# A change to a kernel

A Trainium2 kernel in raw Bass for eight cores. Each change is traced through the code before it is run; then its result is given, and at the end why.

## The inputs

From the reference program:

~~~python
kernel_name = 'mk_sandwich_d1_jaxref_1024_7beb0c'
def setup_inputs(seed: int = 0):
    np.random.seed(seed)
    _w = jnp.asarray
    def _L0_attn_setup():
        import jax, jax.numpy as jnp
        import numpy as np
        NUM_HEADS = 16
        HEAD_DIM = 64
        DIM = NUM_HEADS * HEAD_DIM
        SCALE = HEAD_DIM ** (-0.25)
        key = jax.random.key(seed)
        ks = jax.random.split(key, 6)
        B, L = (2, 2048)
        s = DIM ** (-0.5)
        return {'x': jax.random.normal(ks[0], (B, L, DIM), dtype=jnp.float32), 'Wq': jax.random.normal(ks[1], (DIM, DIM), dtype=jnp.float32) * s, 'Wk': jax.random.normal(ks[2], (DIM, DIM), dtype=jnp.float32) * s, 'Wv': jax.random.normal(ks[3], (DIM, DIM), dtype=jnp.float32) * s, 'Wo': jax.random.normal(ks[4], (DIM, DIM), dtype=jnp.float32) * s, 'bo': jnp.zeros((DIM,), dtype=jnp.float32)}
    _L0_attn_in = _L0_attn_setup()
    def _L0_ffn_setup():
        import jax, jax.numpy as jnp
        import numpy as np
        D_IN, D_HID = (1024, 4096)
        def _ternary(key, shape):
            return jax.random.randint(key, shape, -1, 2).astype(jnp.float32)
        def _tlin(x, w, s):
            return jnp.einsum('bsi,oi->bso', x, w) * s
        key = jax.random.key(seed)
        ks = jax.random.split(key, 12)
        inv = lambda fan: 1.0 / np.sqrt(fan).astype(np.float32)
        return {'x': jax.random.normal(ks[0], (4, 2048, D_IN), dtype=jnp.float32), 'w1_w': _ternary(ks[1], (D_HID, D_IN)), 'w1_s': jax.random.uniform(ks[2], (D_HID,), dtype=jnp.float32) * inv(D_IN), 'w2_w': _ternary(ks[3], (D_HID, D_IN)), 'w2_s': jax.random.uniform(ks[4], (D_HID,), dtype=jnp.float32) * inv(D_IN), 'h1_w': _ternary(ks[5], (D_HID, D_HID)), 'h1_s': jax.random.uniform(ks[6], (D_HID,), dtype=jnp.float32) * inv(D_HID), 'h2_w': _ternary(ks[7], (D_HID, D_HID)), 'h2_s': jax.random.uniform(ks[8], (D_HID,), dtype=jnp.float32) * inv(D_HID), 'w3_w': _ternary(ks[9], (D_IN, D_HID)), 'w3_s': jax.random.uniform(ks[10], (D_IN,), dtype=jnp.float32) * inv(D_HID)}
    _L0_ffn_in = _L0_ffn_setup()
    _d = {
        "L0_attn_x": _L0_attn_in["x"],
        "L0_attn_Wq": _L0_attn_in["Wq"],
        "L0_attn_Wk": _L0_attn_in["Wk"],
        "L0_attn_Wv": _L0_attn_in["Wv"],
        "L0_attn_Wo": _L0_attn_in["Wo"],
        "L0_attn_bo": _L0_attn_in["bo"],
        "L0_ffn_w1_w": _L0_ffn_in["w1_w"],
        "L0_ffn_w1_s": _L0_ffn_in["w1_s"],
        "L0_ffn_w2_w": _L0_ffn_in["w2_w"],
        "L0_ffn_w2_s": _L0_ffn_in["w2_s"],
        "L0_ffn_h1_w": _L0_ffn_in["h1_w"],
        "L0_ffn_h1_s": _L0_ffn_in["h1_s"],
        "L0_ffn_h2_w": _L0_ffn_in["h2_w"],
        "L0_ffn_h2_s": _L0_ffn_in["h2_s"],
        "L0_ffn_w3_w": _L0_ffn_in["w3_w"],
        "L0_ffn_w3_s": _L0_ffn_in["w3_s"],
    }
    _x0 = _d["L0_attn_x"]
    _d["L0_attn_x"] = jax.random.normal(jax.random.fold_in(jax.random.key(seed), 1), (8, 4096, 1024), dtype=_x0.dtype)
    del _x0
    return _d
~~~

## The kernel

This version passes the check below. Parts that the changes do not touch are left out, as marked.

~~~python
import contextlib
import numpy as np
import concourse.bass as bass
import concourse.mybir as mybir
from concourse.bass_utils import run_bass_kernel_spmd
F32 = mybir.dt.float32
BF16 = mybir.dt.bfloat16
I32 = mybir.dt.int32
AF = mybir.ActivationFunctionType
ALU = mybir.AluOpType
EPS = 1e-5
T, D, HID, NHP = 4096, 1024, 4096, 8
DC = D // 128
HC = HID // 128
NU = T // 128
NB = T // 512
NP = NB * NHP
BPP = 16
NK = NP * BPP
NSLOT = 5
def make_order():
    base = []
    def group(key, n):
        base.append(("mm", key, n))
    def point(*what):
        base.append(("at",) + what)
    for u in range(4):
        base.append(("T", u))
    for g in range(NB):
        todo = [("K", 0, g)] + [("V", 0, 4 * g + i) for i in range(4)]
        if g == 0:
            todo.append(("Q", 0, 0))
        for i, key in enumerate(todo):
            group(key, DC)
            if g + 1 < NB and i < 4:
                base.append(("T", 4 * (g + 1) + i))
    late = [("Q", hp, g) for g in (2, 3, 4, 5) for hp in range(NHP)]
    early = [("Q", hp, g) for g in (1, 6, 7) for hp in range(NHP)]
    for key in [("K", 1, g) for g in range(6)]:
        group(key, DC)
    for hp in range(NHP):
        point("pair", hp)
        todo = []
        if hp < NHP - 1:
            todo += [("K", hp + 1, g) for g in range(0 if hp else 6, NB)] + [("Q", hp + 1, 0)]
        if hp < 3:
            todo += [("V", 1, c) for c in range(11 * hp, min(11 * hp + 11, NU))]
        else:
            n = 2 if hp < NHP - 1 else 16
            todo += early[2 * (hp - 3):2 * (hp - 3) + n]
        for key in todo:
            group(key, DC)
    for key in late[:8]:
        group(key, DC)
    late = late[8:]
    for b in range(NB + 1):
        def between(i):
            if b:
                group(("W", b - 1, i // 4, i % 4), HC)
            else:
                for key in late[3 * i:3 * i + 3]:
                    group(key, DC)
        if b < NB:
            point("z", b)
            for oh in range(2):
                for t in range(4):
                    group(("Z", b, oh, t), NHP)
            point("zst", b, 0)
            for i in range(8):
                between(i)
                if i in (2, 3, 4, 5):
                    group(("X", b, i - 2), 1)
                if i < 3:
                    point("zst", b, i + 1)
                if i < 4:
                    point("res", b, i)
                if 1 <= i < 5:
                    point("ln2", b, i - 1)
        else:
            for i in range(8):
                between(i)
            break
        if b:
            point("ln3", b - 1)
        for s in range(HC // 4 + 1):
            if s < HC // 4:
                for i in range(4):
                    group(("U", b, 4 * s + i), DC)
            if s:
                for i in range(4):
                    group(("G", b, 4 * s - 4 + i), DC)
                if b and s <= 4:
                    point("fin", b - 1, s - 1)
        for s in range(2):
            for oc in range(HC):
                group(("H", b, s, oc), HC)
    point("ln3", NB - 1)
    for t in range(4):
        point("fin", NB - 1, t)
    z_at, h_at, pair_at, p = {}, {}, [], 0
    for it in base:
        if it[0] == "mm":
            if it[1][0] == "H" and it[1][2:] == (0, 0):
                h_at[it[1][1]] = p
            p += it[2]
        elif it[:2] == ("at", "z"):
            z_at[it[2]] = p
        elif it[:2] == ("at", "pair"):
            pair_at.append(p)
    fall = []
    lead = 12
    for b in range(NB):
        gap = 16 if b else 10
        end = z_at[b] - lead * gap - 16
        if b == 0:
            to = [pair_at[0]] + [p + 3 * DC for p in pair_at[1:]] + [end]
            for hp in range(NHP):
                fall += [to[hp] + i * (to[hp + 1] - to[hp]) // BPP for i in range(BPP)]
        else:
            n = NHP * BPP - lead
            fall += [h_at[b - 1] + i * (end - h_at[b - 1]) // n for i in range(n)]
        fall += [end + i * gap for i in range(lead)]
    order, p, k = [], 0, 0
    due, after = [], []
    def bursts():
        nonlocal k
        while k < len(fall) and fall[k] <= p:
            order.append(("B", k))
            for a in after:
                order.append(("at", "scale", a))
            after.clear()
            if k >= BPP and k % BPP == 3:
                due.append(k // BPP - 1)
            k += 1
    for it in base:
# ... lines 136 to 143 left out
        for j in range(it[2]):
            n = len(order)
            if k < len(fall) and fall[k] <= p:
                if j > lo:
                    order.append(("mm", it[1], lo, j))
# ... lines 149 to 151 left out
        order.append(("mm", it[1], lo, it[2]))
    assert k == len(fall) and not due and not after
    return order
GROUP_LEN = {"K": DC, "Q": DC, "V": DC, "Z": NHP, "X": 1, "N": 1, "U": DC, "G": DC,
             "H": HC, "W": HC}
def build_program():
    ORDER = make_order()
    FX, EVN, kq, KQ = {}, {}, 0, {}
    n_act = n_dve = 0
    for it in ORDER:
        if it[0] == "mm" and it[3] == GROUP_LEN[it[1][0]]:
            key = it[1]
            FX[key] = len(FX)
            if key[0] in "KQVN":
                n_act += 1
                EVN[key] = n_act
                if key[0] in "KQ":
                    KQ[key] = kq
                    kq += 1
            else:
                n_dve += 1
                EVN[key] = n_dve
    BY_FX = {i: key for key, i in FX.items()}
    WB = {}
# ... lines 176 to 180 left out
    USES = {}
    SLABS = []
    def slab_of(key, j):
        kind = key[0]
        if kind == "Z":
            return key[1], "wo", key[2]
        if kind == "U":
            return key[1], "w1", key[2] // 4
        if kind == "G":
            return key[1], "w2", key[2] // 4
        if kind == "H":
            return key[1], ("h1", "h2")[key[2]], key[3]
        return key[1], "w3", key[2] * 4 + j // 8
    for it in ORDER:
        if it[0] == "mm" and it[1][0] in "ZUGHW":
            for j in range(it[2], it[3]):
                use = slab_of(it[1], j)
                if use not in USES:
                    USES[use] = len(SLABS)
                    SLABS.append(None)
                SLABS[USES[use]] = (use[1:], it[1], j)
    FIRST = {}
# ... lines 203 to 206 left out
    def keep_block(what):
        return WB[what] % 3 if what[0] not in ("wo", "w3") else 0
    def from_input(n):
        return SLABS[n][1][1] <= keep_block(SLABS[n][0])
    def kept(n):
        return SLABS[n][1][1] == keep_block(SLABS[n][0])
    def n_kept(n):
        return sum(kept(i) for i in range(n % NSLOT, n + 1, NSLOT))
    nc = bass.Bass("TRN2", target_bir_lowering=False)
    x_h = nc.dram_tensor("x", [T, D], F32, kind="ExternalInput").ap()
    wk_h = nc.dram_tensor("Wk", [128, NHP * D], F32, kind="ExternalInput").ap()
    wq_h = nc.dram_tensor("Wq", [128, NHP * D], F32, kind="ExternalInput").ap()
    wv_h = nc.dram_tensor("Wv", [2, 128, DC * 512], F32, kind="ExternalInput").ap()
    bo_h = nc.dram_tensor("bo", [D], F32, kind="ExternalInput").ap()
    w_h = {"wo": nc.dram_tensor("Wo", [2, 128, 4096], F32, kind="ExternalInput").ap()}
    for nm, n in (("w1", HC // 4), ("w2", HC // 4), ("h1", HC), ("h2", HC), ("w3", 8)):
        w_h[nm] = nc.dram_tensor(nm + "w", [n, 128, 4096], F32, kind="ExternalInput").ap()
    scl_h = {nm: nc.dram_tensor(nm + "s", [128, HC], F32, kind="ExternalInput").ap()
             for nm in ("w1", "w2", "h1", "h2")}
    w3s_h = nc.dram_tensor("w3s", [D], F32, kind="ExternalInput").ap()
    out_h = nc.dram_tensor("out", [T, D], F32, kind="ExternalOutput").ap()
    k_s = nc.dram_tensor("k_s", [NHP, 128, T], BF16, kind="Internal").ap()
    q_s = nc.dram_tensor("q_s", [NHP, 128, T], BF16, kind="Internal").ap()
    v_s = nc.dram_tensor("v_s", [NHP, 128, T], BF16, kind="Internal").ap()
    y_s = nc.dram_tensor("y_s", [T, D], F32, kind="Internal").ap()
    wb_s = nc.dram_tensor("wb_s", [len(WB), 128, 4096], BF16, kind="Internal").ap()
    with contextlib.ExitStack() as top:
        top.enter_context(nc.allow_low_precision(reason="bf16 matmul operand staging"))
        base = (nc.sbuf_base + 31) // 32 * 32
        top.enter_context(nc.sbuf_tensor("arena", [128, 207 * 512], BF16))
        def at(name, cols, dt, kb):
            return nc.alloc_sbuf_tensor_at(name, [128, cols], dt, offset=base + int(kb * 1024))
        def sem(name):
            return top.enter_context(nc.semaphore(name))
# ... lines 241 to 244 left out
        acc = at("acc", 1024, F32, 46)
        hi, lo = at("hi", 1024, BF16, 50), at("lo", 1024, BF16, 52)
        oS, rs = at("oS", 512, F32, 54), at("rs", 512, F32, 56)
        oT = at("oT", NHP * 512, BF16, 58)
        lnT = at("lnT", DC * 512, BF16, 66)
        HBa = at("HBa", HC * 512, BF16, 74)
        HBb = at("HBb", HC * 512, BF16, 106)
        ftm = at("ftm", 4 * D, F32, 106)
        zb = [at(f"zb{t}", D, F32, 122 + 4 * t) for t in range(4)]
        tmpg = [at(f"tmpg{i}", 2048, F32, 122 + 8 * i) for i in range(2)]
        slab = [at(f"slab{i}", 4096, BF16, 138 + 8 * i) for i in range(NSLOT)]
        stmp = [at(f"stmp{i}", 2048, BF16, 178 + 4 * i) for i in range(2)]
        htmp = [at(f"htmp{i}", 1024, F32, 178 + 4 * i) for i in range(2)]
        xy = [at(f"xy{i}", D, F32, 186 + 4 * i) for i in range(2)]
        bo_sb, s3b = at("bo_sb", D, F32, 194), at("s3b", D, F32, 198)
        lnT1 = [at(f"lnT1_{g}", DC * 512, BF16, 74 + 8 * g) for g in range(NB)]
        wk, wq = at("wk", NHP * D, BF16, 138), at("wq", NHP * D, BF16, 162)
        wv = at("wv", DC * 512, BF16, 154)
        xr = [at(f"xr{i}", D, F32, 4 * i) for i in range(8)]
        l2tm = [at("l2tm0", D, BF16, 178), at("l2tm1", D, BF16, 180)]
        kst = [at(f"kst{i}", 512, BF16, 182 + i) for i in range(4)]
        vst = [at("vst0", 2048, BF16, 66), at("vst1", 2048, BF16, 70)]
        scl = {nm: at(f"scl_{nm}", HC, F32, 202 + i / 8)
               for i, nm in enumerate(("w1", "w2", "h1", "h2"))}
        ident = at("ident", 128, BF16, 202.5)
        ones = at("ones", 64, BF16, 202.75)
        iden_i = at("iden_i", 128, I32, 203)
        cst = at("cst", 8, F32, 203.5)
        bst1 = at("bst1", 12, F32, 204)
        bstz = at("bstz", 12, F32, 204 + 1 / 16)
        bst2 = at("bst2", 12, F32, 204 + 2 / 16)
        bst3 = at("bst3", 12, F32, 204 + 3 / 16)
        mv1 = at("mv1", 8, F32, 204 + 4 / 16)
        rs1 = at("rs1", 8, F32, 204 + 5 / 16)
        mvz = at("mvz", 8, F32, 204 + 6 / 16)
# ... lines 280 to 284 left out
        PS = top.enter_context(nc.psum_tensor("PS", [128, 8 * 512], F32))
        def bank(i):
            return PS[:, i * 512:(i + 1) * 512]
        def bank16(i):
            return bank(i).bitcast(BF16)
        def gbank(key):
            return 6 + FX[key] % 2
        iota_done, consts_done = sem("iota_done"), sem("consts_done")
        x_ld = [sem(f"x_ld{i}") for i in range(8)]
        s1_st, s1_v, s1_a, s1_r, ln1_n = (sem("s1_st"), sem("s1_v"), sem("s1_a"), sem("s1_r"),
                                          sem("ln1_n"))
        t1_tr, t1_ev = sem("t1_tr"), sem("t1_ev")
        wk_ld = [sem("wk_ld0"), sem("wk_ld")]
        wq_ld = [sem("wq_ld0"), sem("wq_ld")]
        wv_ld = sem("wv_ld")
        slab_st = [sem(f"slab_st{i}") for i in range(NSLOT)]
        slab_ld = [sem(f"slab_ld{i}") for i in range(NSLOT)]
        g_mm, a_ev, d_ev, w_free = sem("g_mm"), sem("a_ev"), sem("d_ev"), sem("w_free")
        kst_st = [sem(f"kst_st{i}") for i in range(4)]
        vst_st = [sem(f"vst_st{i}") for i in range(2)]
        kv_ld = [sem(f"kv_ld{i}") for i in range(2)]
        s_mm, p_exp, p_sum, o_done, os_ev = (sem("s_mm"), sem("p_exp"), sem("p_sum"),
                                             sem("o_done"), sem("os_ev"))
        os_c = sem("os_c")
        hi_ev, lo_ev, rs_r, o_norm = sem("hi_ev"), sem("lo_ev"), sem("rs_r"), sem("o_norm")
        xy_ld = [sem(f"xy_ld{i}") for i in range(2)]
        xy_use = sem("xy_use")
        c_ld = sem("c_ld")
        z_st, z_v, z_a, z_r, z_n = (sem("z_st"), sem("z_v"), sem("z_a"), sem("z_r"), sem("z_n"))
        l2_st, l2_v, l2_a, l2_r, l2_n = (sem("l2_st"), sem("l2_v"), sem("l2_a"), sem("l2_r"),
                                         sem("l2_n"))
        l3_st, l3_v, l3_a, l3_r, l3_n = (sem("l3_st"), sem("l3_v"), sem("l3_a"), sem("l3_r"),
                                         sem("l3_n"))
        y_st = [sem(f"y_st{t}") for t in range(4)]
        silu_ev, gelu_ev, out_st = sem("silu_ev"), sem("gelu_ev"), sem("out_st")
        def drained(key):
            return (a_ev if key[0] in "KQVN" else d_ev), EVN[key]
        def done(key):
            return g_mm, FX[key] + 1
        def ends(it):
            return it[0] == "mm" and it[3] == GROUP_LEN[it[1][0]]
        def released(n):
            what, key, j = SLABS[n]
            if key[0] == "W" and j % 32 != 31:
                return w_free, key[1] * 6 + key[2] * 3 + j // 8 + 1
            return done(key)
        def x_use(b, t):
            return 8 * b - 4 + t if b else t
        def f_use(b, t):
            return (8 * b + 8 if b < NB - 1 else 8 * NB - 4) + t
        def sync_prog(e):
            for nm in ("w1", "w2", "h1", "h2"):
                e.dma_start(scl[nm][:, :], scl_h[nm]).then_inc(c_ld, 16)
            for u in range(8):
                e.dma_start(xr[u][:, :], x_h[u * 128:(u + 1) * 128, :]).then_inc(x_ld[u], 16)
            def load_pair(i):
                b, hp = divmod(i, NHP)
                if b == 0:
                    for r in range(2):
                        e.wait_ge(vst_st[r], 16 * 4 * (hp // 4 + 1))
                last = max(KQ["Q", hp, b], KQ["K", hp, NB - 1])
                for r in range(4):
                    e.wait_ge(kst_st[r], 16 * len(range(r, last + 1, 4)))
                if i >= 2:
                    e.wait_ge(o_done, i - 1)
                e.dma_start(kT[i % 2][:, :], k_s[hp]).then_inc(kv_ld[i % 2], 16)
                e.dma_start(qT[i % 2][:, :], q_s[hp][:, b * 512:(b + 1) * 512]) \
                    .then_inc(kv_ld[i % 2], 16)
                e.dma_start(vt[i % 2][:, :], v_s[hp]).then_inc(kv_ld[i % 2], 16)
            def load_x(b, t):
                m = x_use(b, t)
                u = 4 * b + t
                if m >= 2:
                    e.wait_ge(xy_use, m - 1)
                e.dma_start(xy[m % 2][:, :], x_h[u * 128:(u + 1) * 128, :]) \
                    .then_inc(xy_ld[m % 2], 16)
            def load_y(b, t):
                m = f_use(b, t)
                u = 4 * b + t
                e.wait_ge(y_st[t], 16 * (b + 1))
                e.wait_ge(xy_use, m - 1)
                e.dma_start(xy[m % 2][:, :], y_s[u * 128:(u + 1) * 128, :]) \
                    .then_inc(xy_ld[m % 2], 16)
            for it in ORDER:
                if it[0] == "T":
                    u = it[1] + 8
                    if u < NU:
                        e.wait_ge(ln1_n, u - 7)
                        e.dma_start(xr[u % 8][:, :], x_h[u * 128:(u + 1) * 128, :]) \
                            .then_inc(x_ld[u % 8], 16)
                    if u == NU + 7:
                        e.dma_start(bo_sb[:, :], bo_h[None, :].to_broadcast([128, D])) \
                            .then_inc(c_ld, 16)
                        e.dma_start(s3b[:, :], w3s_h[None, :].to_broadcast([128, D])) \
                            .then_inc(c_ld, 16)
                elif it[0] == "B":
                    i, s = divmod(it[1], BPP)
                    if i + 1 < NP and s == (11 if i + 1 < NHP else 1):
                        load_pair(i + 1)
                elif it[0] == "mm":
                    key = it[1]
                    if key[0] in "ZUGHW":
                        for j in range(it[2], it[3]):
                            n = USES[slab_of(key, j)]
                            if FIRST[n] == (key, j) and kept(n):
                                e.wait_ge(slab_ld[n % NSLOT], 16 * (n // NSLOT + 1))
                                e.dma_start(wb_s[WB[SLABS[n][0]]], slab[n % NSLOT][:, :]) \
                                    .then_inc(slab_st[n % NSLOT], 16)
                    if not ends(it):
                        continue
                    if key[0] in "KQ":
                        dst = (k_s if key[0] == "K" else q_s)[key[1]]
                        r = KQ[key] % 4
                        e.wait_ge(*drained(key))
                        e.dma_start(dst[:, key[2] * 512:(key[2] + 1) * 512], kst[r][:, :]) \
                            .then_inc(kst_st[r], 16)
                        if key == ("K", 1, 0):
                            load_pair(0)
                    elif key[0] == "V" and key[2] % 4 == 3:
                        half, c = key[1:]
                        e.wait_ge(*drained(key))
                        e.dma_start(
                            v_s[4 * half:4 * half + 4].rearrange("n p c -> p n c")
                            [:, :, (c - 3) * 128:(c + 1) * 128],
                            vst[c // 4 % 2][:, :].rearrange("p (n c) -> p n c", n=4)) \
                            .then_inc(vst_st[c // 4 % 2], 16)
                    elif key[0] == "Z" and key[2:] == (0, 0):
                        load_x(key[1], 0)
                        load_x(key[1], 1)
                    elif key[0] == "W" and key[2:] == (1, 1):
                        load_y(key[1], 0)
                        load_y(key[1], 1)
                elif it[:2] == ("at", "res"):
                    b, t = it[2:]
                    u = 4 * b + t
                    e.wait_ge(xy_use, x_use(b, t) + 1)
                    e.dma_start(y_s[u * 128:(u + 1) * 128, :], zb[t][:, :]).then_inc(y_st[t], 16)
                    if t < 2:
                        load_x(b, t + 2)
                elif it[:2] == ("at", "fin"):
                    b, t = it[2:]
                    u = 4 * b + t
                    e.wait_ge(xy_use, f_use(b, t) + 1)
                    e.dma_start(out_h[u * 128:(u + 1) * 128, :], ftm[:, t * D:(t + 1) * D]) \
                        .then_inc(out_st, 16)
                    if t < 2:
                        load_y(b, t + 2)
            e.wait_ge(out_st, 16 * NU)
        def gpsimd_prog(e):
            e.iota(iden_i[:, :], [[1, 128]], base=0, channel_multiplier=-1) \
                .then_inc(iota_done, 1)
            e.wait_ge(iota_done, 1)
            e.tensor_single_scalar(ident[:, :], iden_i[:, :], 0, ALU.is_equal) \
                .then_inc(consts_done, 1)
            e.memset(ones[:, :], 1.0).then_inc(consts_done, 1)
            e.memset(cst[:, 0:1], EPS).then_inc(consts_done, 1)
            e.dma_start(wk[:, 0:2 * D], wk_h[:, 0:2 * D]).then_inc(wk_ld[0], 16)
            e.dma_start(wv[:, :], wv_h[0]).then_inc(wv_ld, 16)
            e.dma_start(wq[:, 0:D], wq_h[:, 0:D]).then_inc(wq_ld[0], 16)
            e.wait_ge(ln1_n, NU - 6)
            e.dma_start(wk[:, 2 * D:], wk_h[:, 2 * D:]).then_inc(wk_ld[1], 16)
            e.dma_start(wq[:, D:], wq_h[:, D:]).then_inc(wq_ld[1], 16)
            e.wait_ge(*done(("V", 0, NU - 1)))
            e.dma_start(wv[:, :], wv_h[1]).then_inc(wv_ld, 16)
            for n in range(len(SLABS)):
                if n >= NSLOT:
                    e.wait_ge(*released(n - NSLOT))
                    if kept(n - NSLOT):
                        e.wait_ge(slab_st[n % NSLOT], 16 * n_kept(n - NSLOT))
                elif n < 2:
                    e.wait_ge(*done(("K", NHP - 1, NB - 1)))
                elif n == 2:
                    e.wait_ge(*done(("V", 1, NU - 1)))
                else:
                    e.wait_ge(*done(("Q", NHP - 1, 5)))
                what = SLABS[n][0]
                src = w_h[what[0]][what[1]] if from_input(n) else wb_s[WB[what]]
                e.dma_start(slab[n % NSLOT][:, :], src).then_inc(slab_ld[n % NSLOT], 16)
        def tensor_prog(e):
            def weights(key, j):
                n = USES[slab_of(key, j)]
                e.wait_ge(slab_ld[n % NSLOT], 16 * (n // NSLOT + 1))
                return slab[n % NSLOT]
            def group_mm(key, j):
                kind, i = key[0], FX[key]
                out = bank(6 + i % 2)
                last = GROUP_LEN[kind] - 1
                if j == 0 and i >= 2:
                    e.wait_ge(*drained(BY_FX[i - 2]))
                if kind in "KQ":
                    hp, g = key[1:]
                    if j == 0:
                        e.wait_ge(t1_ev, 4 * (g + 1))
                        e.wait_ge((wk_ld if kind == "K" else wq_ld)[hp >= (2 if kind == "K" else 1)],
                                  16)
                    w = wk if kind == "K" else wq
                    lhsT = w[:, hp * D + j * 128:hp * D + (j + 1) * 128]
                    rhs = lnT1[g][:, j * 512:(j + 1) * 512]
                elif kind == "V":
                    half, c = key[1:]
                    if j == 0:
                        e.wait_ge(t1_ev, 4 * (c // 4) + 4)
                        e.wait_ge(wv_ld, 16 * (half + 1))
                    o = j * 512 + c % 4 * 128
                    lhsT = lnT1[c // 4][:, o:o + 128]
                    rhs = wv[:, j * 512:(j + 1) * 512]
                elif kind == "Z":
                    b, oh, t = key[1:]
                    if j == 0 and oh == 0 and t == 0:
                        e.wait_ge(o_norm, NHP * (b + 1))
                    w = weights(key, j) if j == 0 else slab[USES[slab_of(key, j)] % NSLOT]
                    lhsT = oT[:, j * 512 + t * 128:j * 512 + t * 128 + 128]
                    rhs = w[:, j * 512:(j + 1) * 512]
                elif kind in "UG":
                    b, oc = key[1:]
                    if kind == "U" and j == 0 and oc == 0:
                        e.wait_ge(*drained(("X", b, 3)))
                    w = weights(key, j) if j == 0 else slab[USES[slab_of(key, j)] % NSLOT]
                    o = (oc % 4 * DC + j) * 128
                    lhsT, rhs = w[:, o:o + 128], lnT[:, j * 512:(j + 1) * 512]
                elif kind == "H":
                    b, s, oc = key[1:]
                    if oc == 0:
                        if s == 0:
                            e.wait_ge(*drained(("G", b, j)))
                        elif j % 2 == 0:
                            e.wait_ge(gelu_ev, HC * b + j // 2 + 1)
                    w = weights(key, j) if j == 0 else slab[USES[slab_of(key, j)] % NSLOT]
                    src = (HBa, HBb)[s]
                    lhsT, rhs = w[:, j * 128:(j + 1) * 128], src[:, j * 512:(j + 1) * 512]
                elif kind == "W":
                    b, half, t = key[1:]
                    if j == 0 and half == 0 and t == 0:
                        e.wait_ge(gelu_ev, HC * (b + 1))
                    w = weights(key, j) if j % 8 == 0 else slab[USES[slab_of(key, j)] % NSLOT]
                    lhsT = HBa[:, j * 512 + t * 128:j * 512 + t * 128 + 128]
                    rhs = w[:, j % 8 * 512:j % 8 * 512 + 512]
                elif kind == "X":
                    b, t = key[1:]
                    e.wait_ge(l2_n, 4 * b + t + 1)
                    for c in range(DC):
                        tr = e.transpose(bank16(6 + i % 2)[:, c * 128:(c + 1) * 128],
                                         l2tm[t % 2][:, c * 128:(c + 1) * 128], ident[:, :])
                    tr.then_inc(g_mm, 1)
                    return
                else:
                    e.wait_ge(lo_ev, key[1] + 1)
                    for part in range(2):
# ... lines 533 to 543 left out
            def burst(k):
# ... lines 545 to 548 left out
                if k < NK:
                    i, s = divmod(k, BPP)
                    if s == 0:
                        e.wait_ge(kv_ld[i % 2], 48 * (i // 2 + 1))
                    for c in range(2):
                        for m in range(2):
                            for h in range(2):
                                o = (2 * s + c) * 128 + 64 * m
                                mm = e.matmul(
                                    bank(2 * c + h)[64 * m:64 * m + 64, :],
                                    kT[i % 2][64 * h:64 * h + 64, o:o + 64],
                                    qT[i % 2][64 * h:64 * h + 64, :], start=True, stop=True)
                    mm.then_inc(s_mm, 1)
                if k:
                    i, s = divmod(k - 1, BPP)
                    if s == 0 and i:
                        e.wait_ge(os_ev, i)
                    for c in range(2):
                        for h in range(2):
                            for r in range(2):
                                o = (2 * s + c) * 128 + 64 * h
                                mm = e.matmul(
                                    bank(4 + r)[64 * h:64 * h + 64, :],
                                    vt[i % 2][64 * r:64 * r + 64, o:o + 64],
                                    pt[(k - 1) % 3][64 * r:64 * r + 64,
                                                    c * 1024 + h * 512:c * 1024 + h * 512 + 512],
                                    start=(s == 0 and c == 0), stop=(s == BPP - 1 and c == 1))
                    if s == BPP - 1:
                        mm.then_inc(o_done, 1)
            e.wait_ge(consts_done, 3)
            for it in ORDER:
                if it[0] == "T":
                    u = it[1]
                    e.wait_ge(ln1_n, u + 1)
                    if u >= 2:
                        e.wait_ge(t1_ev, u - 1)
                    for j in range(DC):
                        tr = e.transpose(bank16(u % 2)[:, j * 128:(j + 1) * 128],
                                         l2tm[u % 2][:, j * 128:(j + 1) * 128], ident[:, :])
# ... lines 588 to 593 left out
        def scalar_prog(e):
            def rstd(var, tmp, dst, a_sem, a_val, r_sem):
                e.activation(tmp, var, AF.Ln, bias=cst[:, 0:1]).then_inc(a_sem, 1)
                e.wait_ge(a_sem, a_val)
                e.activation(dst, tmp, AF.Exp, scale=-0.5).then_inc(r_sem, 1)
            def rstd_1(u):
                k = u % 4
                e.wait_ge(s1_v, u + 1)
                if u >= 4:
                    e.wait_ge(ln1_n, u - 3)
                rstd(mv1[:, 2 * k + 1:2 * k + 2], rs1[:, 2 * k:2 * k + 1],
                     rs1[:, 2 * k + 1:2 * k + 2], s1_a, u + 1, s1_r)
            def rstd_z(b, t):
                m = 4 * b + t
                e.wait_ge(z_v, m + 1)
                if b:
                    e.wait_ge(z_n, m - 3)
                rstd(mvz[:, 2 * t + 1:2 * t + 2], rsz[:, 2 * t:2 * t + 1],
                     rsz[:, 2 * t + 1:2 * t + 2], z_a, m + 1, z_r)
            def rstd_2(b, t):
                m = 4 * b + t
                e.wait_ge(l2_v, m + 1)
                if b:
                    e.wait_ge(l2_n, m - 3)
                rstd(mv2[:, 2 * t + 1:2 * t + 2], rs2[:, 2 * t:2 * t + 1],
                     rs2[:, 2 * t + 1:2 * t + 2], l2_a, m + 1, l2_r)
            def rstd_3(b):
                e.wait_ge(l3_v, 4 * (b + 1))
                if b:
                    e.wait_ge(l3_n, 4 * b)
                rstd(mv3[:, :].rearrange("p (t k) -> p t k", k=2)[:, :, 1], rs3[:, 0:4],
                     rs3[:, 4:8], l3_a, b + 1, l3_r)
            def silu(b, s):
                m = b * (HC // 4) + s
                e.wait_ge(*drained(("U", b, 4 * s + 3)))
                if s >= 2:
                    e.wait_ge(*drained(("G", b, 4 * s - 5)))
                if b == 0 and s == 1:
                    for r in range(4):
                        e.wait_ge(kst_st[r], 16 * len(range(r, len(KQ), 4)))
                e.activation(stmp[s % 2][:, :], tmpg[s % 2][:, :], AF.Silu).then_inc(silu_ev, 1)
            def gelu(b, s, oc):
                dst = (HBb, HBa)[s]
                e.wait_ge(*drained(("H", b, s, oc)))
                if s == 0 and oc == 1 and b:
                    e.wait_ge(out_st, 16 * 4 * b)
                if s == 1 and oc == 1:
                    e.wait_ge(*done(("H", b, 0, HC - 1)))
                e.activation(dst[:, (oc - 1) * 512:(oc + 1) * 512], htmp[oc // 2 % 2][:, :],
                             AF.Gelu).then_inc(gelu_ev, 1)
            e.wait_ge(consts_done, 3)
            rstd_1(0)
            rstd_1(1)
            late = None
            n_b = sum(1 for it in ORDER if it[0] == "B")
            for it in ORDER:
                if it[0] == "T":
                    u = it[1]
                    if u + 2 < NU:
                        rstd_1(u + 2)
                    e.wait_ge(t1_tr, u + 1)
# ... lines 655 to 658 left out
                elif it[0] == "B":
                    k = it[1]
                    if k < NK:
                        e.wait_ge(s_mm, k + 1)
                        if k >= 3:
                            e.wait_ge(p_sum, 2 * (k - 2))
                        e.activation(pt[k % 3][:, :], PS[:, 0:2048], AF.Exp,
                                     scale=0.125).then_inc(p_exp, 1)
                    if late:
                        gelu(*late)
                        late = None
                    n_b -= 1
                elif ends(it):
                    key = it[1]
                    if key[0] in "KQ":
                        m = KQ[key]
                        e.wait_ge(*done(key))
                        if m >= 4:
                            e.wait_ge(kst_st[m % 4], 16 * (m // 4))
                        e.copy(kst[m % 4][:, :], bank(gbank(key))).then_inc(a_ev, 1)
                    elif key[0] == "V":
                        half, c = key[1:]
                        m = half * 8 + c // 4
                        e.wait_ge(*done(key))
                        if m >= 2 and c % 4 == 0:
                            e.wait_ge(vst_st[m % 2], 16 * (m // 2))
# ... lines 685 to 690 left out
                    elif key[0] == "H" and key[3] % 2:
                        if late:
                            gelu(*late)
                        late = key[1:]
                        if n_b == 0 or key[3] == HC - 1:
                            gelu(*late)
                            late = None
                    elif key[0] == "N":
                        i = key[1]
                        e.wait_ge(*done(key))
                        if i:
                            e.wait_ge(o_norm, i)
# ... lines 703 to 711 left out
        def vector_prog(e):
            def stats(bst, src, mv, st_sem, n, v_sem):
                for k in range(2):
                    e.bn_stats(bst[:, 6 * k:6 * k + 6], src[:, k * 512:(k + 1) * 512]) \
                        .then_inc(st_sem, 1)
                e.wait_ge(st_sem, 2 * n + 2)
                e.bn_aggr(mv, bst[:, :].rearrange("p (k c) -> p k c", c=6)).then_inc(v_sem, 1)
            def normalize(dst, src, mean, rstd, done):
                e.tensor_scalar(dst, src, mean, rstd, ALU.subtract, ALU.mult).then_inc(done, 1)
            def stats_1(u):
                k = u % 4
                e.wait_ge(x_ld[u % 8], 16 * (u // 8 + 1))
                if u >= 4:
                    e.wait_ge(ln1_n, u - 3)
                if u:
                    e.wait_ge(s1_v, u)
                stats(bst1, xr[u % 8], mv1[:, 2 * k:2 * k + 2], s1_st, u, s1_v)
            def norm_1(u):
                k = u % 4
                e.wait_ge(s1_r, u + 1)
                if u >= 2:
                    e.wait_ge(t1_tr, u - 1)
                normalize(l2tm[u % 2][:, :], xr[u % 8][:, :], mv1[:, 2 * k:2 * k + 1],
                          rs1[:, 2 * k + 1:2 * k + 2], ln1_n)
            def sums(k, c):
                p = pt[k % 3]
                if k % BPP == 0:
                    if c == 0:
                        e.wait_ge(p_exp, k + 1)
                        if k:
                            e.wait_ge(lo_ev, k // BPP)
                        e.tensor_add(acc[:, :], p[:, 0:1024], p[:, 1024:2048]).then_inc(p_sum, 2)
                else:
                    e.wait_ge(p_exp, k + 1)
                    e.wait_ge(p_sum, 2 * k + c)
                    e.tensor_add(acc[:, :], acc[:, :], p[:, c * 1024:(c + 1) * 1024]) \
                        .then_inc(p_sum, 1)
            def o_out(i):
                e.wait_ge(o_done, i + 1)
                if i:
                    e.wait_ge(o_norm, i)
                e.tensor_copy(oS[:, :], bank(4)).then_inc(os_c, 1)
                e.wait_ge(os_c, i + 1)
                e.tensor_add(oS[:, :], oS[:, :], bank(5)).then_inc(os_ev, 1)
            def sum_hi(i):
                e.wait_ge(p_sum, 2 * BPP * (i + 1))
                if i:
                    e.wait_ge(*done(("N", i - 1)))
                e.tensor_copy(hi[:, :], acc[:, :]).then_inc(hi_ev, 1)
            def sum_lo(i):
                e.wait_ge(hi_ev, i + 1)
                e.tensor_sub(lo[:, :], acc[:, :], hi[:, :]).then_inc(lo_ev, 1)
            def drain(key):
                kind = key[0]
                src = bank(gbank(key))
                e.wait_ge(*done(key))
                if kind == "U":
                    b, oc = key[1:]
                    s = oc // 4
                    if oc % 4 == 0:
                        if s >= 2:
                            e.wait_ge(silu_ev, b * (HC // 4) + s - 1)
                        else:
                            for t in (2 * s, 2 * s + 1):
                                e.wait_ge(y_st[t], 16 * (b + 1))
                                e.wait_ge(l2_n, 4 * b + t + 1)
                    e.tensor_scalar(tmpg[s % 2][:, oc % 4 * 512:oc % 4 * 512 + 512], src,
                                    scl["w1"][:, oc:oc + 1], None, ALU.mult).then_inc(d_ev, 1)
                elif kind == "G":
                    b, oc = key[1:]
                    s = oc // 4
                    e.wait_ge(silu_ev, b * (HC // 4) + s + 1)
                    e.scalar_tensor_tensor(
                        HBa[:, oc * 512:(oc + 1) * 512], src, scl["w2"][:, oc:oc + 1],
                        stmp[s % 2][:, oc % 4 * 512:oc % 4 * 512 + 512],
                        ALU.mult, ALU.mult).then_inc(d_ev, 1)
                elif kind == "H":
                    b, s, oc = key[1:]
                    n = HC * b + s * (HC // 2) + oc // 2
                    if oc % 2 == 0:
                        if s or oc >= 4:
                            e.wait_ge(gelu_ev, n - 1)
                        elif oc < 4:
                            e.wait_ge(*drained(("G", b, HC - 1)))
                    e.tensor_scalar(htmp[oc // 2 % 2][:, oc % 2 * 512:oc % 2 * 512 + 512], src,
                                    scl[("h1", "h2")[s]][:, oc:oc + 1], None, ALU.mult) \
                        .then_inc(d_ev, 1)
                elif kind == "Z":
                    b, oh, t = key[1:]
                    e.tensor_add(zb[t][:, oh * 512:oh * 512 + 512], src,
                                 bo_sb[:, oh * 512:oh * 512 + 512]).then_inc(d_ev, 1)
                elif kind == "X":
                    b, t = key[1:]
                    dst = lnT[:, :].rearrange("p (j c) -> p j c", c=512) \
                        [:, :, t * 128:(t + 1) * 128]
                    e.tensor_copy(dst, bank16(gbank(key)).rearrange("p (j c) -> p j c", c=128)) \
                        .then_inc(d_ev, 1)
                elif kind == "W":
                    b, half, t = key[1:]
                    m = 4 * b + t
                    f = ftm[:, t * D:(t + 1) * D]
                    e.tensor_mul(f[:, half * 512:half * 512 + 512], src,
                                 s3b[:, half * 512:half * 512 + 512]).then_inc(d_ev, 1)
                    if half:
                        e.wait_ge(*drained(key))
                        if m:
                            e.wait_ge(l3_v, m)
# ... lines 819 to 821 left out
            def stats_z(b, t):
                m = 4 * b + t
                e.wait_ge(*drained(("Z", b, 1, t)))
                if m:
                    e.wait_ge(z_v, m)
                if b:
                    e.wait_ge(z_n, m - 3)
                stats(bstz, zb[t], mvz[:, 2 * t:2 * t + 2], z_st, m, z_v)
# ... lines 830 to 844 left out
            def norm_2(b, t):
                m = 4 * b + t
                e.wait_ge(l2_r, m + 1)
                if t >= 2:
                    e.wait_ge(*done(("X", b, t - 2)))
                normalize(l2tm[t % 2][:, :], zb[t][:, :], mv2[:, 2 * t:2 * t + 1],
                          rs2[:, 2 * t + 1:2 * t + 2], l2_n)
            def finish(b, t):
                m = 4 * b + t
                n = f_use(b, t)
                f = ftm[:, t * D:(t + 1) * D]
                e.wait_ge(l3_r, b + 1)
                normalize(f, f, mv3[:, 2 * t:2 * t + 1], rs3[:, 4 + t:5 + t], l3_n)
                e.wait_ge(l3_n, m + 1)
                e.wait_ge(xy_ld[n % 2], 16 * (n // 2 + 1))
                e.tensor_add(f, f, xy[n % 2][:, :]).then_inc(xy_use, 1)
            stats_1(0)
            stats_1(1)
            for u in range(NU):
                norm_1(u)
                if u + 2 < NU:
                    stats_1(u + 2)
            e.wait_ge(c_ld, 16 * 6)
            rest = None
            for it in ORDER:
                if it[0] == "B":
                    k = it[1]
                    if rest is not None:
                        sums(rest, 1)
                        rest = None
                    if k > NK + 1 or k == 0:
                        continue
                    i, s = divmod(k, BPP)
                    if s == 0:
                        o_out(i - 1)
                        sums(k - 1, 0)
                        sums(k - 1, 1)
                        sum_hi(i - 1)
                    else:
                        if s == 1 and i:
                            sum_lo(i - 1)
# ... lines 886 to 888 left out
                elif ends(it):
                    if it[1][0] not in "KQVN":
                        drain(it[1])
                    if rest is not None:
                        sums(rest, 1)
                        rest = None
                elif it[:2] == ("at", "scale"):
                    i = it[2]
                    b, hp = divmod(i, NHP)
                    e.wait_ge(rs_r, i + 1)
                    if b:
                        e.wait_ge(*done(("Z", b - 1, 1, 3)))
                    e.tensor_mul(oT[:, hp * 512:(hp + 1) * 512], oS[:, :],
                                 rs[:, :]).then_inc(o_norm, 1)
                elif it[:2] == ("at", "zst"):
# ... lines 904 to 918 left out
def _get_program():
    if not _prog_cache:
        _prog_cache[0] = build_program()
    return _prog_cache[0]
def kernel(**inputs):
    x = np.ascontiguousarray(np.asarray(inputs["L0_attn_x"], dtype=np.float32))
    B = x.shape[0]
    assert x.shape[1:] == (T, D)
    nc = _get_program()
    def arr(k):
        return np.ascontiguousarray(np.asarray(inputs[k], dtype=np.float32))
    def slabs(k, per):
        w = arr(k)
        No, Ni = w.shape
        w = w.reshape(No // (128 * per), per, 128, Ni // 128, 128)
        return np.ascontiguousarray(w.transpose(0, 4, 1, 3, 2)).reshape(
            No // (128 * per), 128, per * Ni)
    def cols(k):
        return np.ascontiguousarray(arr(k).reshape(-1, 128).T)
    def by_cols(k, width):
        w = arr(k).reshape(D // 128, 128, D // width, width)
        return w.transpose(2, 1, 0, 3)
    def by_pair(k):
        return np.ascontiguousarray(by_cols(k, 128).transpose(1, 0, 2, 3)).reshape(128, -1)
    def halves(k):
        return np.ascontiguousarray(by_cols(k, 512)).reshape(2, 128, -1)
# ... lines 945 to 959 left out
~~~

## The check

Each version is built for the chip and then run in the instruction-level simulator with its race detector on. The run must end, and the outputs must be finite and agree with the reference within bounds. A version can fail by a data race, a semaphore race, a deadlock, NaN or inf, wrong values, a read of memory that it has not written, or a refusal by the build. The simulator fills memory that was never written with NaN and refuses most reads of bytes that still belong to an earlier tile.

## Change 1, to the kernel above

~~~diff
--- before.py
+++ after.py
@@ -34,25 +34,28 @@
             group(key, DC)
             if g + 1 < NB and i < 4:
                 base.append(("T", 4 * (g + 1) + i))
-    late = [("Q", hp, g) for g in (2, 3, 4, 5) for hp in range(NHP)]
-    early = [("Q", hp, g) for g in (1, 6, 7) for hp in range(NHP)]
-    for key in [("K", 1, g) for g in range(6)]:
+    for key in [("K", 1, g) for g in range(NB)]:
         group(key, DC)
-    for hp in range(NHP):
-        point("pair", hp)
-        todo = []
-        if hp < NHP - 1:
-            todo += [("K", hp + 1, g) for g in range(0 if hp else 6, NB)] + [("Q", hp + 1, 0)]
-        if hp < 3:
-            todo += [("V", 1, c) for c in range(11 * hp, min(11 * hp + 11, NU))]
-        else:
-            n = 2 if hp < NHP - 1 else 16
-            todo += early[2 * (hp - 3):2 * (hp - 3) + n]
+    point("pair", 0)
+    v = [("V", 1, c) for c in range(NU)]
+    for hp in range(1, NHP):
+        if hp == 5:
+            point("pair", 1)
+        todo = [("Q", hp, 0)]
+        if hp > 1:
+            todo += [("K", hp, g) for g in range(NB)]
+        todo += v[:11] if hp > 1 else []
+        v = v[11:] if hp > 1 else v
         for key in todo:
             group(key, DC)
-    for key in late[:8]:
+    n_late = 39
+    late = [("Q", hp, g) for g in (1, 6, 7, 2, 3, 4, 5) for hp in range(NHP)]
+    for key in late[:-n_late]:
         group(key, DC)
-    late = late[8:]
+    late = late[-n_late:]
+    for key in late[:15]:
+        group(key, DC)
+    late = late[15:]
     for b in range(NB + 1):
         def between(i):
             if b:
@@ -113,9 +116,10 @@
         gap = 16 if b else 10
         end = z_at[b] - lead * gap - 16
         if b == 0:
-            to = [pair_at[0]] + [p + 3 * DC for p in pair_at[1:]] + [end]
-            for hp in range(NHP):
-                fall += [to[hp] + i * (to[hp + 1] - to[hp]) // BPP for i in range(BPP)]
+            n = 3 * BPP + 8
+            fall += [pair_at[0] + i * (pair_at[1] - pair_at[0]) // n for i in range(n)]
+            m = NHP * BPP - n
+            fall += [pair_at[1] + i * (end - pair_at[1]) // m for i in range(m)]
         else:
             n = NHP * BPP - lead
             fall += [h_at[b - 1] + i * (end - h_at[b - 1]) // n for i in range(n)]
@@ -259,7 +263,7 @@
         bo_sb, s3b = at("bo_sb", D, F32, 194), at("s3b", D, F32, 198)
         lnT1 = [at(f"lnT1_{g}", DC * 512, BF16, 74 + 8 * g) for g in range(NB)]
         wk, wq = at("wk", NHP * D, BF16, 138), at("wq", NHP * D, BF16, 162)
-        wv = at("wv", DC * 512, BF16, 154)
+        wv = [at("wv0", DC * 512, BF16, 154), at("wv1", DC * 512, BF16, 186)]
         xr = [at(f"xr{i}", D, F32, 4 * i) for i in range(8)]
         l2tm = [at("l2tm0", D, BF16, 178), at("l2tm1", D, BF16, 180)]
         kst = [at(f"kst{i}", 512, BF16, 182 + i) for i in range(4)]
@@ -309,7 +313,7 @@
         hi_ev, lo_ev, rs_r, o_norm = sem("hi_ev"), sem("lo_ev"), sem("rs_r"), sem("o_norm")
         xy_ld = [sem(f"xy_ld{i}") for i in range(2)]
         xy_use = sem("xy_use")
-        c_ld = sem("c_ld")
+        c_ld, b_ld = sem("c_ld"), sem("b_ld")
         z_st, z_v, z_a, z_r, z_n = (sem("z_st"), sem("z_v"), sem("z_a"), sem("z_r"), sem("z_n"))
         l2_st, l2_v, l2_a, l2_r, l2_n = (sem("l2_st"), sem("l2_v"), sem("l2_a"), sem("l2_r"),
                                          sem("l2_n"))
@@ -372,14 +376,9 @@
                         e.wait_ge(ln1_n, u - 7)
                         e.dma_start(xr[u % 8][:, :], x_h[u * 128:(u + 1) * 128, :]) \
                             .then_inc(x_ld[u % 8], 16)
-                    if u == NU + 7:
-                        e.dma_start(bo_sb[:, :], bo_h[None, :].to_broadcast([128, D])) \
-                            .then_inc(c_ld, 16)
-                        e.dma_start(s3b[:, :], w3s_h[None, :].to_broadcast([128, D])) \
-                            .then_inc(c_ld, 16)
                 elif it[0] == "B":
                     i, s = divmod(it[1], BPP)
-                    if i + 1 < NP and s == (11 if i + 1 < NHP else 1):
+                    if i + 1 < NP and s == (10 if i + 1 < NHP else 1):
                         load_pair(i + 1)
                 elif it[0] == "mm":
                     key = it[1]
@@ -409,6 +408,8 @@
                             vst[c // 4 % 2][:, :].rearrange("p (n c) -> p n c", n=4)) \
                             .then_inc(vst_st[c // 4 % 2], 16)
                     elif key[0] == "Z" and key[2:] == (0, 0):
+                        if key[1] == 0:
+                            e.wait_ge(*done(("V", 1, NU - 1)))
                         load_x(key[1], 0)
                         load_x(key[1], 1)
                     elif key[0] == "W" and key[2:] == (1, 1):
@@ -439,13 +440,15 @@
             e.memset(ones[:, :], 1.0).then_inc(consts_done, 1)
             e.memset(cst[:, 0:1], EPS).then_inc(consts_done, 1)
             e.dma_start(wk[:, 0:2 * D], wk_h[:, 0:2 * D]).then_inc(wk_ld[0], 16)
-            e.dma_start(wv[:, :], wv_h[0]).then_inc(wv_ld, 16)
+            e.dma_start(wv[0][:, :], wv_h[0]).then_inc(wv_ld, 16)
             e.dma_start(wq[:, 0:D], wq_h[:, 0:D]).then_inc(wq_ld[0], 16)
             e.wait_ge(ln1_n, NU - 6)
+            e.dma_start(wv[1][:, :], wv_h[1]).then_inc(wv_ld, 16)
             e.dma_start(wk[:, 2 * D:], wk_h[:, 2 * D:]).then_inc(wk_ld[1], 16)
             e.dma_start(wq[:, D:], wq_h[:, D:]).then_inc(wq_ld[1], 16)
-            e.wait_ge(*done(("V", 0, NU - 1)))
-            e.dma_start(wv[:, :], wv_h[1]).then_inc(wv_ld, 16)
+            e.wait_ge(s_mm, 1)
+            e.dma_start(bo_sb[:, :], bo_h[None, :].to_broadcast([128, D])).then_inc(b_ld, 16)
+            e.dma_start(s3b[:, :], w3s_h[None, :].to_broadcast([128, D])).then_inc(b_ld, 16)
             for n in range(len(SLABS)):
                 if n >= NSLOT:
                     e.wait_ge(*released(n - NSLOT))
@@ -487,7 +490,7 @@
                         e.wait_ge(wv_ld, 16 * (half + 1))
                     o = j * 512 + c % 4 * 128
                     lhsT = lnT1[c // 4][:, o:o + 128]
-                    rhs = wv[:, j * 512:(j + 1) * 512]
+                    rhs = wv[half][:, j * 512:(j + 1) * 512]
                 elif kind == "Z":
                     b, oh, t = key[1:]
                     if j == 0 and oh == 0 and t == 0:
@@ -798,6 +801,8 @@
                         .then_inc(d_ev, 1)
                 elif kind == "Z":
                     b, oh, t = key[1:]
+                    if (b, oh, t) == (0, 0, 0):
+                        e.wait_ge(b_ld, 16 * 2)
                     e.tensor_add(zb[t][:, oh * 512:oh * 512 + 512], src,
                                  bo_sb[:, oh * 512:oh * 512 + 512]).then_inc(d_ev, 1)
                 elif kind == "X":
@@ -864,7 +869,7 @@
                 norm_1(u)
                 if u + 2 < NU:
                     stats_1(u + 2)
-            e.wait_ge(c_ld, 16 * 6)
+            e.wait_ge(c_ld, 16 * 4)
             rest = None
             for it in ORDER:
                 if it[0] == "B":
~~~

### Trace

1. Hunks in order.
 - `make_order`: K(1) for all eight g, two `pair` points instead of eight, new K/Q/V order, late Q list re-cut with `n_late = 39`.
 - `fall`, b == 0: 56 bursts from `pair_at[0]` to `pair_at[1]`, then 72 to `end`.
 - `wv` becomes two buffers, at 154 and 186 KiB.
 - New semaphore `b_ld`.
 - sync: the bo/s3b loads are removed, `load_pair` moves from s == 11 to 10, and a wait on V(1,31) goes before the first `load_x`.
 - gpsimd: `wv[1]` loads earlier without the V(0,31) wait; bo/s3b load after `s_mm` 1.
 - tensor: `rhs = wv[half]`.
 - vector: `b_ld` 32 at Z(0,0,0); `c_ld` falls from 96 to 64.

2. Is every group still issued once? K: hp 0 in the g loop, hp 1 next, hp 2..7 in the new loop. Q g=0: hp 0 at first, hp 1..7 in the loop. V half 1: `v[:11]` at hp 2, 3 and 4 gives 11+11+10 = 32. Late Q: 7·8 = 56; `late[:-39]` is 17, then 15, then 24, which `between` takes as 8·3. Nothing is lost or doubled, so KQ still has 128 entries.

3. Positions in matmul units. The g loop gives 48 + 7·40 = 328. K(1) brings 392 = `pair_at[0]`. Q(1,0) ends at 400; hp 2 runs to 560, hp 3 to 720, hp 4 (19 groups) to 872 = `pair_at[1]`. Then hp 5 to 944, hp 6 to 1016, hp 7 to 1088. The 17 late groups run to 1224, the 15 to 1344 = `z_at[0]`. `end` = 1344 − 120 − 16 = 1208.
 The burst list is 56 + 72 + 12 = 140, the same as 128 + 12 before. It rises: the 56 end at 863, the 72 run from 872 to 1203, the lead runs from 1208 to 1318.

4. Does `load_pair` on the in-order sync program ever wait on a store which it issues later? It waits for `last = max(KQ["Q", hp, b], KQ["K", hp, NB - 1])`.
 - Pair 1: k=10, at 477; Q(1,0) ended at 400.
 - Pair 2: k=26, at 614; K(2,7) ended at 472.
 - Pair 3: k=42, at 752; K(3,7) ended at 632.
 - Pair 4: k=58, at 881; K(4,7) ended at 792. The wait `16 * 4 * (hp // 4 + 1)` = 128 needs V(1,31), which ended at 872.
 - Pair 5: k=74, at 956; K(5,7) ended at 944.
 - Pair 6: k=90, at 1030, against 1016.
 - Pair 7: k=106, at 1105, against 1088.
 - Pair 8: s == 1, k=113, at 1138; Q(0,1), first of late, ended at 1096.
 - Pair 9: k=129, at 1218; Q(1,1) ended at 1104.
 The smallest margin is 12 units, and it is positive. Each wait `o_done >= i - 1` is met by burst 16(i−1), earlier in the order (pair 2 needs burst 16). This closes against deadlock.

5. Does s == 10 reuse kT/qT/vt too early? Pair i+1 overwrites the slot of pair i−1, and `e.wait_ge(o_done, i - 1)`, read with the called index i+1, waits for pair i−1's last PV. The Trainium skill says that matmuls complete in program order, so the score matmuls are finished too.

6. Bytes of `wv[1]`: DC·512·2 = 8192, so 186..194. Aliases are xy0 (186..190) and xy1 (190..194); kst ends at 186 and bo_sb starts at 194. The first xy writer is `load_x(0, 0)` at Z(0,0,0), now behind `e.wait_ge(*done(("V", 1, NU - 1)))`, after the last read of `wv[1]`. Later xy writes follow in the same sync program.
 wv0 at 154..162 is under slab 2, which waits for V(1,31), later than every V(0). Slabs 0 and 1 cover wk and wait for K(7,7), still the last K. Slabs 3 and 4 cover wq and wait for Q(7,5), the last Q in the new list. Z(0) needs only the two wo slabs, so those later waits cannot hold it.

7. `wv_ld` now has its second DMA issued earlier. Could a mixture of two loads meet V(0)'s wait for 16? Pool issues `wv[1]` after `ln1_n >= 26`. norm_1(25) waits for `t1_tr` 24, that is T 23. In the order T 23 is paired with g == 4, after V(0,0), whose `wv_ld` 16 wait the tensor program has passed. Thus `wv[0]` has landed before the second load is issued, and later waits for 16 are already met. The line incrementing `t1_tr` is left out; its use as the transposes' count is taken from the printed waits. Half 1 waits for 32, the sum of both.

8. bo_sb and s3b (194..202): who writes before the first read? Pool, two fp32 DMAs with `b_ld` 16 each; vector waits for 32 before the first Z add, and W's `s3b` read is later on vector. No printed buffer shares those bytes. Casting is absent, so either queue is legal. `c_ld` has four scl loads left, and 64 is their sum. `s_mm` 1 comes from burst 0 at 392; before it the tensor engine needs from Pool only wk's first 2·D columns, wv and wq's first D, all issued earlier. wk's and wq's remainder is also issued before the `s_mm` wait.

9. Buffers over lnT1. zb (122..138) lies on lnT1_6 and lnT1_7. Before z the late list has issued g = 1, 6, 7, 2; only g = 3, 4, 5 remain in `between`. The Z drain waits on `done`, after those groups. lnT1_3..5 span 98..122; HBa, HBb and ftm write there only after the U and G groups, behind all Q.
 vst (66..74) lies under lnT: the vst stores are complete before pair 4's load, hence before Z and X. kst under stmp keeps silu's wait for all 128 stores.

10. Sums, N and scale at the denser spacing. Pair 7's N becomes due at k=131 (1238), its scale comes around the next burst after the boundary, about 1248, before z at 1344. exp k needs sums to k−3, which vector finishes by burst k−1 in its own order, so 4.67 units between bursts creates no backward wait. Where N is inserted is partly left out, as are burst's opening waits; the printed asserts on `due` and `after` still end with the same final bursts.
 T uses banks 0 and 1; K(0,7) waits for `t1_ev` 32, so burst 0 does not meet unread transposes.

11. Weighing: no hazard was followed to a failure. The riskiest new access is `wv[1]` over the xy buffers, closed by the V(1,31) wait before `load_x`; next is pair 5's load with 12 units of margin. The forecast is that the version passes.

Verdict before the run: it passes the check (chance of passing: 90 in 100).

### Result

The version passed the check. It also gave the right result on a Trainium2 chip.

## Why change 1 passed

A near version read memory that it had not written, or went out of bounds:

~~~text
RuntimeError: Attempt to read data for sbuf tensor lnT1_6_87 (id: 51) accessed memory that's potentially conflicting with
  - zb0_62 (line 242, 
~~~

From that version to this one:

~~~diff
--- before.py
+++ after.py
@@ -50,5 +50,5 @@
             group(key, DC)
     n_late = 39
-    late = [("Q", hp, g) for g in range(1, NB) for hp in range(NHP)]
+    late = [("Q", hp, g) for g in (1, 6, 7, 2, 3, 4, 5) for hp in range(NHP)]
     for key in late[:-n_late]:
         group(key, DC)
@@ -460,5 +460,5 @@
                     e.wait_ge(*done(("V", 1, NU - 1)))
                 else:
-                    e.wait_ge(*done(("Q", NHP - 1, NB - 1)))
+                    e.wait_ge(*done(("Q", NHP - 1, 5)))
                 what = SLABS[n][0]
                 src = w_h[what[0]][what[1]] if from_input(n) else wb_s[WB[what]]
~~~

The tightest place is the list of Q groups left to run after the block-0 Z groups. Each `lnT1[g]` is 8 KiB starting at 74 + 8·g, so `lnT1_6` is 122..130 and `lnT1_7` is 130..138. `zb0` to `zb3` start at 122 and fill the same 16 KiB. The Z(0) drains write `zb`, so no Q of g 6 or 7 may remain by then.

`late` holds 56 groups. `late[:-n_late]` issues 17 and `late[:15]` issues 15, so 32 run before `point("z", b)`. With `for g in (1, 6, 7, 2, 3, 4, 5)` those are g = 1, 6, 7, 2. The 24 left for `between` are g = 3, 4, 5, whose buffers end at 122. `e.wait_ge(*done(key))` in the Z drain covers the earlier groups, since `g_mm` counts in order.

The near version used `range(1, NB)`: the first 32 were g = 1..4 and g = 5, 6, 7 stayed in `between`. Its message names a read of `lnT1_6` conflicting with `zb0`; the reader is a Q group of g 6 taking `rhs = lnT1[g]` after a Z drain wrote `zb0`, since every K and V group, the other readers of `lnT1`, runs before the Z groups. The message itself reports the clash of the two buffers over shared bytes. Its other line follows the list: the last Q is now Q(7,5), before it was Q(7,7).

The trace in hindsight. The forecast was right. Step 9 decided it: it put `zb` over `lnT1_6` and `lnT1_7` and found g = 3, 4, 5 left.

Step 4 is false in "The smallest margin is 12 units": its own pair 4 line has the load at 881 against V(1,31) at 872, which is 9; pair 5 has 12. Step 11 repeats the slip with "next is pair 5's load". Both margins are positive, so the conclusion stands.

Step 8 is false in "needs from Pool only": the tensor program also waits for `consts_done` 3, raised by Pool before those loads.

Step 9 is loose in "only after the U and G groups": the G drains themselves write `HBa`, over `lnT1_3` from oc 24 on, while later G groups are still to run. Those writes are still behind all Q, so its conclusion stands.

Steps 7 and 10 lean partly on left-out lines, the `t1_tr` increment and the place of N. The pass shows no fault there on the run.

To carry over. When a reordered work list is cut by count into a part before and a part after a buffer is reused, enumerate which items fall in each part and compare the byte ranges they still read with the new owner's range.
